# A change to a kernel

A Trainium2 kernel in raw Bass for eight cores. Each change is traced through the code before it is run; then its result is given, and at the end why.

## The inputs

From the reference program:

~~~python
kernel_name = 'mk_audio_tower_d1_tok_aud1d768_r4_ddd79c'
~~~

The reference program's inputs, by name, type and shape, before any split over the cores:

~~~text
x: float32 [8, 120000]
L0_tok_conv_w0: float32 [128, 1, 10]
L0_tok_ln_g0: float32 [128]
L0_tok_ln_b0: float32 [128]
L0_tok_conv_w1: float32 [128, 128, 3]
L0_tok_ln_g1: float32 [128]
L0_tok_ln_b1: float32 [128]
L0_tok_conv_w2: float32 [128, 128, 3]
L0_tok_ln_g2: float32 [128]
L0_tok_ln_b2: float32 [128]
L0_tok_conv_w3: float32 [128, 128, 3]
L0_tok_ln_g3: float32 [128]
L0_tok_ln_b3: float32 [128]
L0_tok_conv_w4: float32 [128, 128, 3]
L0_tok_ln_g4: float32 [128]
L0_tok_ln_b4: float32 [128]
L0_tok_conv_w5: float32 [128, 128, 2]
L0_tok_ln_g5: float32 [128]
L0_tok_ln_b5: float32 [128]
L0_tok_conv_w6: float32 [128, 128, 2]
L0_tok_ln_g6: float32 [128]
L0_tok_ln_b6: float32 [128]
L0_tok_fln_g: float32 [128]
L0_tok_fln_b: float32 [128]
L0_tok_proj_w: float32 [128, 192]
L0_tok_proj_b: float32 [192]
L0_attn_w_qkv: float32 [576, 192]
L0_attn_w_proj: float32 [192, 192]
L0_attn_b_proj: float32 [192]
L0_ffn_gate_weight: float32 [8, 192]
L0_ffn_gate_bias: float32 [8]
L0_ffn_w1: float32 [8, 128, 192]
L0_ffn_w2: float32 [8, 192, 128]
L0_ffn_w3: float32 [8, 128, 192]
L0_ffn_sw1: float32 [128, 192]
L0_ffn_sw2: float32 [192, 128]
L0_ffn_sw3: float32 [128, 192]
~~~

## The kernel

This version passes the check below. Parts that the changes do not touch are left out, as marked.

~~~python
import math
from contextlib import ExitStack
import numpy as np
import concourse.bass as bass
from concourse import mybir
f32 = mybir.dt.float32
f16 = mybir.dt.float16
bf16 = mybir.dt.bfloat16
i32 = mybir.dt.int32
ACT = mybir.ActivationFunctionType
ALU = mybir.AluOpType
AX = mybir.AxisListType
CH = 128
BATCH, POS_ALL = 8, 374
CORES = 8
POS = -(-POS_ALL // CORES)
POS_PAD = POS + 1
# ... lines 18 to 21 left out
LAYER_COLS = [STEP0 >> l for l in range(6)]
STEPS = BATCH * POS_PAD * 64 // STEP0
BN = 6
EPS_SUM = CH * 1e-5
ROOT_CH = math.sqrt(CH)
QUAD, HALF = 4, 2
COLS = 512
XROWS = HALF * TAPS[0] * QUAD
SROWS = 3 * TAPS[0] * QUAD
X_LEN = STEP0 * (STEPS + 2) + 8
FRONT_SIZES = {"mask": XROWS, "chunk_sum": 8, "w0": CH, "w0_rows": QUAD * CH, "take_high": 1}
# ... lines 33 to 38 left out
G0, G1, G2, G3 = range(4)
FIRST = {G0: 1, G1: 1, G2: 1, G3: 2}
LAST = {G0: STEPS, G1: STEPS, G2: STEPS, G3: STEPS + 3}
UNITS = [("L0", 6), ("L0", 7), (G2, 0), (G2, 1), ("L0", 0), ("L0", 1), (G0, 0), ("L0", 2), (G0, 1), ("L0", 3),
         (G1, 0), ("L0", 4), (G1, 1), ("L0", 5), (G3, 0), (G3, 1)]
BEHIND = [1] * 4 + [0] * 12
UNIT = {kind: u for u, kind in enumerate(UNITS)}
BANK = [0, 1, 2, 0, 1, 2, 0, 1, 2, 0, 1, 2, 0, 1, 2, 1]
STAGE = [u % 4 for u in range(16)]
VECTOR_CASTS = [[], [UNIT[G2, 1]], [], [], [UNIT[G3, 0]]]
VECTOR_HIGH = [u for place in VECTOR_CASTS for u in place]
TILES = {G0: [(1, t) for t in range(8)], G1: [(1, t) for t in range(8, 16)],
         G2: [(2, t) for t in range(8)],
         G3: [(3, t) for t in range(4)] + [(4, 0), (4, 1), (5, 0)]}
# ... lines 53 to 60 stand in the diff
EARLY_OPS = 2
TAIL_STEPS = {3: (2, STEPS + 1), 4: (3, STEPS + 2), 5: (4, STEPS + 3)}
HALO_UNIT = [("L0", 7), (G1, 1), (G2, 1), (G3, 0), (G3, 1)]
def first_step(kind):
    return 0 if kind == "L0" else FIRST[kind]
def last_step(kind):
    return STEPS - 1 if kind == "L0" else LAST[kind]
# ... lines 68 to 70 left out
    return layer not in TAIL_STEPS or TAIL_STEPS[layer][0] <= s <= TAIL_STEPS[layer][1]
# ... lines 72 to 75 left out
def unit_active(u, s):
    kind, b = UNITS[u]
    return active(kind, s) if kind == "L0" else bool(half_tiles(kind, s, b))
def half_order(s):
    return (1, 0) if s > STEPS else (0, 1)
def halves(g):
    return [(s, b) for s in range(FIRST[g], LAST[g] + 1) for b in half_order(s) if half_tiles(g, s, b)]
def half_count(g, s, b):
    return halves(g).index((s, b)) + 1 if (s, b) in halves(g) else step_count(g, s)
# ... lines 85 to 88 left out
    return all(active(kind, s) and layer_active(layer, s) for s in (n - 1, n))
def halo_count(layer, n):
    return sum(halo_made(layer, x) for x in range(n + 1))
def in_order(u, s):
    return ORDER.index((u, s)) + 1
def units_at(n):
    units = [u for u in range(16) if unit_active(u, n - BEHIND[u])]
    return units if n <= STEPS else sorted(units, key=lambda u: (UNITS[u] == (G3, 0), u))
ORDER = [(u, n - BEHIND[u]) for n in range(STEPS + 4) for u in units_at(n)]
def vector_high(u, s):
    return u in VECTOR_HIGH or s > STEPS or (UNITS[u], s) == ((G2, 0), STEPS)
def high_count(u, s):
    return sum(vector_high(*x) == vector_high(u, s) for x in ORDER[:in_order(u, s)])
POOL_UNITS = sum(len(units_at(n)) for n in range(STEPS + 1))
# ... lines 103 to 107 left out
def conv_tower(nc, d, keep):
    lasting, gain_s, WH, WL, H5, M, bias, ones, wt, loads, splits = keep
    ident, gains = lasting[:, 0:128], lasting[:, 128:144]
    ctx = ExitStack()
    with ctx:
# ... lines 113 to 124 left out
        W = sb("conv_w", [128, 16, CH])
        Wsum = sb("conv_w_sum", [128, 16])
        w0sum = sb("w0_sum", [TAPS[0], 1])
        w0c = sb("w0_centred", [TAPS[0], CH])
        row_sum = sb("w0_rows_sum", [SROWS, QUAD])
        row_high = sb("w0_rows_high", [SROWS, QUAD, CH], f16)
# ... lines 131 to 135 left out
        Q = sb("window_products", [XROWS, COLS])
        RX = sb("window_scales", [128, 4 * XROWS])
        XHL = sb("windows_high_low", [XROWS, 2, COLS], f16)
        raw = [sb(f"raw_{n}", list(hi.shape)) for n, (_, hi, _) in enumerate(splits)]
        S = sb("windows_stacked", [SROWS, HALF, COLS], f16)
        H = [sb(f"act{l}", [128, 2, LAYER_COLS[l] + 2], f16) for l in range(5)]
# ... lines 142 to 151 left out
        zeros = sb("zeros", [128, 2, 1], f16)
        A = [sb(f"gelu{k}", [128, COLS]) for k in range(4)]
        T = [sb(f"scaled{k}", [128, 8, CH]) for k in range(2)]
        stats = sb("stats", [128, 4, BN])
        roots = {k: [sb(f"rsqrt_{k}_{n}", [128, w]) for n in range(3)] for k, w in (("g", 8), ("x", 32))}
        Y = [ps(f"Y{k}", [128, 8, CH]) for k in range(2)]
        E = [ps(f"E{k}", [128, COLS]) for k in range(3)]
        GB = ps("gram_bank", [128, COLS])
# ... lines 160 to 162 left out
        group_root = {g: root_tiles("g", *((spare, 7 * CH) if g == G3 else (GB, GROUP_ROOT_AT)), 8) for g in range(4)}
# ... lines 164 to 182 left out
        qkv_made = sem("proj_qkv_made")
        bias_cleared = sem("bias_buffers_cleared")
        bias_rounded = sem("bias_high_done")
# ... lines 186 to 210 left out
        gelu_done = sem("gelu_done")
        high_done = {of: sem(f"high_done_{name}") for of, name in ((True, "vector"), (False, "scalar"))}
        low_done = sem("low_done")
        halo = [sem(f"halo{l}") for l in range(5)]
# ... lines 215 to 217 left out
        def every_target(u):
            kind, k = UNITS[u]
            if kind == "L0":
                return [(0, 1 + COLS * k, 0, COLS)]
            if kind == G0:
                return [(1, 1 + COLS * k, 0, COLS)]
            if kind == G1:
                return [(1, 1 + 1024 + COLS * k, 0, COLS)]
            if kind == G2:
                return [(2, 1 + COLS * k, 0, COLS)]
            if k == 0:
                return [(3, 1, 0, COLS)]
            return [(4, 1, 0, 256), (5, None, 256, 128)]
        def act_cols(layer, part, col, n, s):
# ... lines 232 to 237 stand in the diff
            kind, part = UNITS[u]
            reader, at = {"L0": (G0 if part < 4 else G1, s), G0: (G2, s - 1), G1: (G2, s - 1),
                          G2: (G3, s), G3: (G3, s)}[kind]
            if at >= FIRST[reader]:
                half = {G2: 0, G3: 1}.get(kind)
                eng.wait_ge(y_ready[reader], step_count(reader, at) if half is None else half_count(reader, at, half))
            for layer, last in enumerate(HALO_UNIT):
# ... lines 245 to 251 stand in the diff
                    ins = nc.scalar.activation(dst, src, ACT.Copy)
            ins.then_inc(high_done[vector_high(u, s)], 1)
        join_turns = GB[:, 0:2 * 128 + 2]
        join_q = GB[:, 2 * 128 + 2:2 * 128 + 2 + D]
        join_bias_q = Y[1][:].rearrange("p t c -> p (t c)")[0:BROWS, 0:D]
        join_bias_kv = Y[1][:].rearrange("p t c -> p (t c)")[0:BROWS, COLS:COLS + 2 * D]
        join_kv = E[0][:, 0:2 * D]
        def stacked(j, g):
            return 48 * (g + 1 + j)
        def wait_low(eng, u, s):
            n = in_order(u, s)
            if n > POOL_UNITS:
                eng.wait_ge(tail_low, n - POOL_UNITS)
            else:
                eng.wait_ge(low_done, n)
        def keep_halo(eng, layer, n, reader, count):
            if not halo_made(layer, n):
                return
# ... lines 270 to 283 stand in the diff
        def _(sp):
            sp.dma_start(front[:], d["front"]).then_inc(consts_in, 16)
            def load_windows(g):
                for j in range(HALF):
                    for k5 in range(2):
                        p = j * 40 + k5 * 20
                        start = (g + 1) * STEP0 + j * 2048 + k5
                        src = d["x5"][:, start:start + 2048]
                        sp.dma_start(X[p:p + 20, :], src.rearrange("k (q n) -> k q n", q=QUAD)).then_inc(x_in, 16)
# ... lines 293 to 306 left out
            def step(n):
                if n <= STEPS:
                    if n >= 1:
                        sp.wait_ge(e_ready, in_order(UNIT["L0", 7], n - 1))
# ... lines 311 to 313 left out
                sp.wait_ge(e_ready, in_order(UNIT["L0", 3], n))
# ... lines 315 to 317 left out
            later = [(dst, src, join_in) for dst, src in loads[:JOIN_LOADS]]
            later += [(w[row:row + src.shape[0]], src, raw_in) for w, (srcs, _, _) in zip(raw, splits) for row, src in srcs]
            later += [(dst, src, later_in) for dst, src in loads[JOIN_LOADS:]]
            share = -(-len(later) // STEPS)
            for n in range(STEPS + 1):
                step(n)
                for dst, src, done in later[n * share:(n + 1) * share]:
                    sp.dma_start(dst, src).then_inc(done, 16)
            sp.wait_ge(x_in, 64 * (STEPS + 2))
            for j in range(HALF):
                sp.wait_ge(s_in[j], stacked(j, STEPS - 1))
            sp.wait_ge(later_in, 16 * (len(loads) - JOIN_LOADS))
        @block.tensor
        def _(pe):
# ... lines 332 to 344 left out
            def gram_v(g):
                pe.wait_ge(q_ready, g + 2)
                for n in range(4):
                    last = nc.tensor.matmul(GB[:, n * 8:n * 8 + 8], Q[:, n * 128:n * 128 + 128], chunk_sum,
                                            start=True, stop=True)
                last.then_inc(v_ready, 1)
            def gram_r(g):
                pe.wait_ge(rx_ready, g + 2)
                for n in range(4):
                    last = nc.tensor.transpose(GB[0:XROWS, n * 128:n * 128 + 128], RX[:, n * XROWS:(n + 1) * XROWS],
                                               ident[:])
                last.then_inc(r_ready, 1)
# ... lines 357 to 361 left out
            def conv(g, s, first=0, count=8, begins=None):
# ... lines 363 to 371 left out
                if g == G0 and first == 0 and halo_count(0, s - 1):
                    pe.wait_ge(halo[0], halo_count(0, s - 1))
                every = tiles_of(g, s)
                mine = [x for x in every if first <= x[0] < first + count]
                for n, layer, t in mine:
# ... lines 377 to 383 left out
                    src = H[layer - 1]
                    k = 0
                    for tap in range(taps):
                        c = 256 * t + tap
                        for part, wt_part in ((0, WH), (0, WL), (1, WH)):
                            last = nc.tensor.matmul(Y[YPAIR[g]][:, n, :], src[:, part, c:c + 255:2], wt_part[:, w + tap, :],
                                                    start=(k == 0), stop=(k == 3 * taps - 1))
                            k += 1
                    if n == half_tiles(g, s, n // 4)[-1]:
# ... lines 393 to 400 stand in the diff
                if not unit_active(u, s):
                    return
                pe.wait_ge(scaled[g], half_count(g, s, b))
                wait_bank(u, n)
                for place in half_tiles(g, s, b):
                    t = place % 4
                    last = nc.tensor.transpose(E[BANK[u]][:, t * 128:t * 128 + 128], T[YPAIR[g]][:, place, :], ident[:])
                last.then_inc(e_ready, 1)
            def layer0(c, n):
# ... lines 410 to 414 left out
                if s == 0 and c < QUAD:
                    rows = slice(0, SROWS // 3)
                    pe.wait_ge(xhigh, 1)
                    nc.tensor.matmul(E[BANK[u]][:], W0P[rows, c, :], XHL[rows, 0, :], start=True, stop=False)
                    nc.tensor.matmul(E[BANK[u]][:], w0_low[:, c, :], XHL[rows, 0, :], start=False, stop=False)
                    pe.wait_ge(xhl_done, 1)
                    nc.tensor.matmul(E[BANK[u]][:], W0P[rows, c, :], XHL[rows, 1, :], start=False, stop=True).then_inc(e_ready, 1)
# ... lines 422 to 424 left out
                nc.tensor.matmul(E[BANK[u]][:], W0P[:, c % 4, :], S[:, c // 4, :], start=True, stop=True)\
                    .then_inc(e_ready, 1)
            def step(n):
# ... lines 428 to 437 left out
                turn(G2, 0, n)
                if active(G1, n):
                    conv(G1, n, 0, 1)
                turn(G2, 1, n)
# ... lines 442 to 447 left out
                turn(G0, 0, n)
# ... lines 449 to 453 left out
                turn(G0, 1, n)
# ... lines 455 to 461 left out
                turn(G1, 0, n)
                layer0(4, n)
                turn(G1, 1, n)
# ... lines 465 to 469 left out
                turn(G3, 0, n)
# ... lines 471 to 474 left out
                turn(G3, 1, n)
                if active(G2, n):
                    conv(G2, n, 6, 2)
            for n in range(STEPS + 1):
                step(n)
            def turn_projection():
                pe.wait_ge(proj_c, 2)
                pe.wait_ge(xhl_done, STEPS + 1)
                pe.wait_ge(scaled[G2], step_count(G2, STEPS))
                nc.tensor.transpose(join_turns[:, 0:128], Pc[:, 0:128], ident)
                nc.tensor.transpose(join_turns[0:D2, 128:256], Pc[:, 128:D], ident)
                nc.tensor.transpose(join_turns[:, 256:257], pbc[:, 0:128], ident[0:1, 0:1])
                nc.tensor.transpose(join_turns[0:D2, 257:258], pbc[:, 128:D], ident[0:1, 0:1]).then_inc(proj_t, 1)
# ... lines 488 to 496 stand in the diff
            turn(G2, 1, n)
            turn_projection()
# ... lines 499 to 509 stand in the diff
            keep_busy(FILL["layer 4 norm"])
            turn(G3, 1, n)
            keep_busy(FILL["layer 4 gelu"])
            n = STEPS + 3
            conv(G3, n, 4, 3, begins=True)
            keep_busy(FILL["layer 5 norm"])
            turn(G3, 1, n)
            keep_busy(FILL["layer 5 gelu"])
        def rsqrt_ops(tiles, source, n, at=0):
            x, xy, a, y0, xs, y1 = (t[:, at:at + n] for t in tiles)
            v = nc.vector
            yield lambda: v.tensor_scalar(x, source, 0.0, EPS_SUM, ALU.max, ALU.add)
            yield lambda: v.tensor_scalar(y0.bitcast(i32), x.bitcast(i32), -0.5, MAGIC, ALU.mult, ALU.add)
# ... lines 523 to 525 left out
            yield lambda: (v.scalar_tensor_tensor(y0, a, NEWTON1[1], y0, ALU.add, ALU.mult),
                           v.scalar_tensor_tensor(xy, a, NEWTON1[1], xs, ALU.add, ALU.mult))[-1]
            yield lambda: v.scalar_tensor_tensor(a, xy, NEWTON2[0], y0, ALU.mult, ALU.mult)
            yield lambda: v.scalar_tensor_tensor(y1, a, NEWTON2[1], y0, ALU.add, ALU.mult)
        @block.vector
        def _(dve):
            done = [0]
            def chained(ins):
                done[0] += 1
                ins.then_inc(setup, 1)
# ... lines 536 to 538 left out
            chained(nc.vector.tensor_scalar(w0sum[:], w0sum[:], -1.0 / CH, None, ALU.mult))
            nc.vector.tensor_tensor(w0c[:], w0, w0sum[:].to_broadcast([TAPS[0], CH]), ALU.add).then_inc(w0_centred, 1)
            chained(nc.vector.reduce_sum(row_sum[:], w0_rows, AX.X))
            nc.vector.tensor_scalar(row_sum[:], row_sum[:], -1.0 / CH, None, ALU.mult).then_inc(row_mean, 1)
# ... lines 543 to 566 left out
            def gram_scale(g):
                dve.wait_ge(r_ready, g + 2)
                if g == 0:
                    dve.wait_ge(e_ready, in_order(UNIT["L0", QUAD - 1], 0))
# ... lines 571 to 581 left out
            def statistics(g, s, places, links, count):
# ... lines 583 to 591 left out
                dve.wait_ge(links, count[0])
            def scale(g, s, b):
# ... lines 594 to 599 left out
                if before:
                    dve.wait_ge(e_ready, in_order(*before[-1]))
# ... lines 602 to 605 left out
            def first_statistics(g, s):
                dve.wait_ge(y_ready[g], half_count(g, s, 0))
                statistics(g, s, half_tiles(g, s, 0), link[g], norm_links[g])
            def norm(g, s, and_gram=False, begun=False):
                if not begun and half_tiles(g, s, 0):
                    first_statistics(g, s)
                if half_tiles(g, s, 1):
                    dve.wait_ge(y_ready[g], half_count(g, s, 1))
# ... lines 614 to 628 left out
            def norm_half_ops(g, s, b, links, made):
                dve.wait_ge(y_ready[g], half_count(g, s, b))
# ... lines 631 to 645 left out
            nc.vector.tensor_scalar(Wsum[:, rest], Wsum[:, rest], -1.0 / CH, None, ALU.mult).then_inc(mean_ready, 1)
# ... lines 647 to 650 left out
            chained(nc.vector.tensor_scalar(Wsum[:, first], Wsum[:, first], -1.0 / CH, None, ALU.mult))
            chained(nc.vector.tensor_tensor(W[:, first, :], W[:, first, :],
                                            Wsum[:, first].unsqueeze(2).to_broadcast([128, TAPS[1], CH]), ALU.add))
            chained(nc.vector.tensor_copy(WH[:, first, :], W[:, first, :]))
            nc.vector.tensor_tensor(WL[:, first, :], W[:, first, :], WH[:, first, :], ALU.subtract).then_inc(first_weights, 1)
            def step(n):
                if active(G2, n - 1):
                    norm(G2, n - 1, begun=True)
                cast(0, n)
                if active(G0, n):
                    norm(G0, n)
                cast(1, n)
                if active(G1, n):
                    norm(G1, n)
# ... lines 665 to 667 left out
                if active(G3, n):
                    norm(G3, n, active("L0", n))
                elif active("L0", n):
# ... lines 671 to 674 left out
                if active(G2, n) and n < STEPS:
                    first_statistics(G2, n)
                cast(4, n)
            def centre_projection():
                dve.wait_ge(join_in, 16 * JOIN_LOADS)
                for w, mean, centred in ((wt["proj"], p_mean, Pc), (wt["proj_b"], pb_mean, pbc)):
# ... lines 681 to 684 left out
                    nc.vector.tensor_tensor(centred[:], w[:], mean[:].to_broadcast(list(w.shape)), ALU.add).then_inc(proj_c, 1)
                    yield
                out_bias, low = slice(3 * D, 5 * D), slice(32, BROWS)
                chained(nc.vector.tensor_copy(bias[:, out_bias], wt["out_bias"][:]))
                yield
                nc.vector.tensor_tensor(bias[low, out_bias], wt["out_bias"][low, :], bias[low, out_bias], ALU.subtract)
            join = centre_projection()
# ... lines 692 to 701 stand in the diff
                low_half(dve, u, n)
                next(between, None)
            n = STEPS + 1
            for _ in join:
# ... lines 706 to 730 left out
            for cols, row in ((slice(D, 3 * D), join_bias_kv), (slice(0, D), join_bias_q)):
                nc.vector.tensor_tensor(bias[low, cols], row[low], bias[low, cols], ALU.subtract)
            norm(G3, n + 1)
            finish(UNIT[G3, 1], n + 1)
            norm(G3, n + 2)
            finish(UNIT[G3, 1], n + 2)
        @block.scalar
        def _(act):
            act.wait_ge(probe_zero, 1)
            nc.scalar.activation(probe[:, 1:2], probe[:, 0:1], ACT.Gelu)
            act.wait_ge(row_link, 1)
            nc.scalar.activation(row_high[:], w0_rows, ACT.Copy).then_inc(row_link, 1)
            act.wait_ge(w_centred, 1)
            nc.scalar.activation(WH[:, TAPS[1]:, :], W[:, TAPS[1]:, :], ACT.Copy).then_inc(w_high, 1)
            act.wait_ge(lasting_in, 16)
            nc.scalar.activation(gain_s[:], gains[:, 0:8], ACT.Copy, scale=ROOT_CH).then_inc(gains_ready, 1)
            act.wait_ge(gains_ready, 1)
            act.wait_ge(act_zero, 2)
            def gelu(u, n):
# ... lines 750 to 759 stand in the diff
                for u in range(16):
                    if unit_active(u, n - BEHIND[u]):
                        gelu(u, n)
                    v, at = (u - 1, n) if u else (15, n - 1)
                    if v not in VECTOR_HIGH and unit_active(v, at - BEHIND[v]):
                        high_half(act, v, at)
            for n in range(STEPS + 1):
                step(n)
            high_half(act, 15, STEPS)
            def split(n):
                act.wait_ge(raw_in, 16 * sum(len(srcs) for srcs, _, _ in splits))
                for k in SPLIT_STEPS.get(n, []):
                    nc.scalar.activation(splits[k][1][:], raw[k][:], ACT.Copy).then_inc(split_high, 1)
            def keep_projection():
                act.wait_ge(proj_t, 1)
                act.wait_ge(bias_cleared, 3)
                for dst, src in ((PT1[:], join_turns[:, 0:128]), (PT2[:], join_turns[0:D2, 128:256]),
                                 (PB1[:, 0:BROWS:32], join_turns[:, 256:257].to_broadcast([128, 2])),
                                 (PB2[:, 0:BROWS:32], join_turns[0:D2, 257:258].to_broadcast([D2, 2]))):
                    nc.scalar.activation(dst, src, ACT.Copy).then_inc(proj_k, 1)
            for n in range(STEPS + 1, STEPS + 4):
                for u in units_at(n):
# ... lines 782 to 787 stand in the diff
                        high_half(act, u, n)
                if n == STEPS + 1:
                    act.wait_ge(qkv_made, 1)
                    nc.scalar.activation(M[:, 0:D], join_q, ACT.Copy)
                    act.wait_ge(qkv_made, 2)
                    nc.scalar.activation(bias[:, 0:D], join_bias_q, ACT.Copy).then_inc(bias_rounded, 1)
                    act.wait_ge(qkv_made, 3)
                    nc.scalar.activation(bias[:, D:3 * D], join_bias_kv, ACT.Copy).then_inc(bias_rounded, 1)
                    act.wait_ge(qkv_made, 4)
                    nc.scalar.activation(M[:, D:3 * D], join_kv, ACT.Copy)
        @block.gpsimd
        def _(pool):
            nc.gpsimd.memset(probe[:], 0.0).then_inc(probe_zero, 1)
            for layer in range(5):
                nc.gpsimd.memset(H[layer][:, :, 0:1], 0.0)
            nc.gpsimd.memset(H5[:, :, (STEPS + 2) * 128:], 0.0)
            for t, value in ((ones, 1.0), (PB1, 0.0), (PB2, 0.0)):
                nc.gpsimd.memset(t[:], value).then_inc(bias_cleared, 1)
            nc.gpsimd.memset(zeros[:], 0.0).then_inc(act_zero, 2)
            pool.wait_ge(act_zero, 2)
            pool.wait_ge(row_mean, 1)
            nc.gpsimd.tensor_tensor(w0_rows, w0_rows, row_sum[:].unsqueeze(2).to_broadcast([SROWS, QUAD, CH]), ALU.add)\
# ... lines 810 to 816 left out
            nc.gpsimd.tensor_tensor(row_high[:], row_high[:], take_high.unsqueeze(2).to_broadcast([SROWS, QUAD, CH]),
                                    ALU.mult).then_inc(row_link, 1)
            pool.wait_ge(row_link, 4)
            nc.gpsimd.tensor_tensor(W0P[:], w0_rows, row_high[:], ALU.add).then_inc(w0_stacked, 1)
            rest = slice(TAPS[1], 16)
            pool.wait_ge(mean_ready, 1)
            nc.gpsimd.tensor_tensor(W[:, rest, :], W[:, rest, :], Wsum[:, rest].unsqueeze(2).to_broadcast([128, 16 - TAPS[1], CH]),
                                    ALU.add).then_inc(w_centred, 1)
            pool.wait_ge(w_high, 1)
            nc.gpsimd.tensor_tensor(WL[:, rest, :], W[:, rest, :], WH[:, rest, :], ALU.subtract).then_inc(weights_ready, 1)
            def step(n):
                for u in units_at(n):
                    kind = UNITS[u]
                    if kind == ("L0", 0):
                        keep_halo(pool, 0, n, G0, step_count(G0, n))
                    if kind == (G0, 0):
                        keep_halo(pool, 1, n, G2, step_count(G2, n - 1))
                    if kind == (G3, 0):
                        keep_halo(pool, 2, n, G3, step_count(G3, n))
                        keep_halo(pool, 3, n, G3, step_count(G3, n))
                    if kind == (G3, 1):
                        keep_halo(pool, 4, n, G3, step_count(G3, n))
                    low_half(pool, u, n)
            for n in range(STEPS + 1):
# ... lines 841 to 850 left out
GPOS = POS_PAD // GROUPS
TOK = BATCH * GPOS
NTOK = GROUPS * TOK
# ... lines 854 to 857 left out
CHUNKS = HEADS // CHUNK
# ... lines 859 to 861 left out
VV_BANKS = [2, 3, 1]
# ... lines 863 to 866 left out
QT_AT, QW_AT, QL_AT, MIX_AT, OVER_AT = 8, 9, 9, 11, 11
# ... lines 868 to 886 left out
def tokens_part(nc, keep, wt, out, S, link, out_left):
    lasting, gain_s, WH, WL, H5, M, bias, ones = keep
    ident, gains = lasting[:, 0:128], lasting[:, 128:144]
    ctx = ExitStack()
    with ctx:
        def sb(name, shape, dt=f32):
            return ctx.enter_context(nc.sbuf_tensor(name, shape, dt))
        B = [ctx.enter_context(nc.psum_tensor(f"bank{k}", [128, COLS], f32)) for k in range(8)]
# ... lines 895 to 909 left out
        Q = sb("queries", [GPOS, GROUPS, HEADS, SLOT])
# ... lines 911 to 916 left out
        VT = [sb(f"values_turned{k}", [128, VTILES, NTOK], f16) for k in range(2)]
# ... lines 918 to 921 left out
        P = [sb(f"weights_turned_{name}", [TOK, GROUPS, HEADS, TOK], f16) for name in ("high", "low")]
# ... lines 923 to 929 left out
        YS = sb("y_rest", [128, NTOK], f16)
# ... lines 931 to 962 left out
                eng.wait_ge(S["hid_low_v"], VECTOR_UL.index(n) + 1)
            else:
                eng.wait_ge(S["hid_low"], n + 1)
        def pair(banks, g):
# ... lines 967 to 975 stand in the diff
                last.then_inc(sem_, 1)
            for g in range(GROUPS):
                k = 0
                for tap in range(TAPS[6]):
                    c = 257 + 2 * TOK * g + tap
                    for part, w in ((0, WH), (0, WL), (1, WH)):
                        last = nc.tensor.matmul(B[0][:, g_cols(g)], H5[:, part, c:c + 2 * TOK - 1:2], w[:, 14 + tap, :],
                                                start=(k == 0), stop=(k == 5))
                        k += 1
            last.then_inc(S["y6"], 1)
            keep_warm(FILL["layer 6 norm"])
            pe.wait_ge(S["t6"], 1)
            turn(lambda g: TA[:, g, :], 2, 128, S["e6"])
            keep_warm(FILL["layer 6 gelu"])
            pe.wait_ge(S["h6"], 1)
            for g in range(GROUPS):
                last = nc.tensor.transpose(B[3][:, g_cols(g)], h6[:, g_cols(g)], ident[:])
            last.then_inc(S["fl_in"], 1)
            keep_warm(FILL["last norm"])
# ... lines 995 to 1020 left out
            for c in range(CHUNKS):
                turn(lambda g: K[:, g, CHUNK * c:CHUNK * (c + 1), :].rearrange("p h d -> p (h d)"), c, 128, S["kt"])
            pe.wait_ge(S["q_s"], GROUPS)
            for g in range(GROUPS):
                for c in range(CHUNKS):
                    n = g * CHUNKS + c
                    last = nc.tensor.transpose(B[7][:, n * GPOS:(n + 1) * GPOS],
                                               Q[:, g, CHUNK * c:CHUNK * (c + 1), :].rearrange("p h d -> p (h d)"),
                                               ident[0:GPOS, 0:GPOS])
            last.then_inc(S["qt"], 1)
            def query_scores(bank, chunks):
                rows = 64 * len(chunks)
                nc.tensor.matmul(B[bank][0:rows, 0:NTOK], near_l[:, 0:rows], near_r[:], start=True, stop=False)
                for c in chunks:
                    r = 64 * (c % 2)
                    for g in range(GROUPS):
                        last = nc.tensor.matmul(B[bank][r:r + 64, g_cols(g)],
                                                QB[:, g * CHUNKS + c, :, :].rearrange("p h q -> p (h q)"),
                                                KT[c][:, g_cols(g)], start=False, stop=(g == GROUPS - 1))
                last.then_inc(S["s0"], 1)
            again(2)
            pe.wait_ge(S["kt_s"], CHUNKS)
            for k in range(2):
# ... lines 1044 to 1046 left out
                for p, bank in enumerate(TURN_BANKS[k]):
                    if k and p:
                        pe.wait_ge(S["vt_v"], p)
                    for c in range(2):
                        for g in range(GROUPS):
                            last = nc.tensor.transpose(B16[bank][:, c * NTOK + g * TOK:c * NTOK + (g + 1) * TOK],
                                                       VN[k][:, g, 4 * p + 2 * c:4 * p + 2 * c + 2, :].rearrange("p h d -> p (h d)"), ident16[:])
                    last.then_inc(S["vt"], 1)
            def vv_scores(n):
                g, half, third = UNITS_VV[n]
                bank = VV_BANKS[n % len(VV_BANKS)]
# ... lines 1058 to 1063 left out
                for k in range(3):
                    c = 3 * third + k
                    last = nc.tensor.matmul(B[bank][:, k * TOK:(k + 1) * TOK], VT[0][rows, c, g_cols(g)], VT[1][rows, c, g_cols(g)],
                                            start=True, stop=True)
                last.then_inc(S["vv"], 1)
# ... lines 1069 to 1074 left out
            def mix(g):
# ... lines 1076 to 1081 left out
                for h in range(HEADS):
# ... lines 1083 to 1085 left out
                    last = nc.tensor.matmul(o, P[1][:, g, h, :], vhl[:, 0, g, h, :], start=False, stop=True)
                last.then_inc(S["av"], 1)
            for n in range(len(UNITS_VV)):
                vv_scores(n)
                for k, chunks in enumerate(((0, 1), (2,))):
                    if n == QS_AT[k]:
                        pe.wait_ge(S["qb"], CHUNK)
                        query_scores(6 + k, chunks)
                if n == QT_AT:
# ... lines 1095 to 1100 stand in the diff
                    pe.wait_ge(S["ex"], len(UNITS_VV))
                nc.tensor.transpose(B[MIXED_BANKS[g]][:, 0:TOK], O[:, g, 0:128], ident).then_inc(S["ot"], 1)
                nc.tensor.transpose(B[MIXED_BANKS[g]][0:D2, TOK:2 * TOK], O[:, g, 128:D], ident).then_inc(S["ot"], 1)
            def out_proj(g):
                pe.wait_ge(S["ot_s"], 2 * (g + 1))
# ... lines 1106 to 1115 left out
            keep_warm(FILL["experts norm"])
            for g in range(GROUPS):
                pe.wait_ge(S["xn"], g + 1)
                for bank, width, cols in zip(NORMED_BANKS[g // 2], (128, D2), (slice(0, 128), slice(128, D))):
                    nc.tensor.transpose(B[bank][0:width, g_cols(g % 2)], xn[:, g, cols], ident).then_inc(S["yt"], 1)
            keep_warm(FILL["experts input"])
            pe.wait_ge(S["yl"], 4)
            for g in range(GROUPS):
# ... lines 1124 to 1129 left out
                last = nc.tensor.matmul(o, YS[0:D2, c], wt["gatebl"][:], start=False, stop=True)
            last.then_inc(S["gate"], 1)
            def hidden(n):
                e = EXPERT_ORDER[n]
                for bank, w, done, free in ((n % 2, "w1", "f1", "silu"), (2 + n % 2, "w3", "f3", "gated")):
                    if n >= 2:
                        pe.wait_ge(S[free], n - 1)
                    o = B[bank][:, 0:NTOK]
# ... lines 1138 to 1142 left out
            def expert_out(n):
# ... lines 1144 to 1146 left out
                elif n == 1:
                    pe.wait_ge(S["sig"], 1)
                elif n == NFE - 1:
# ... lines 1150 to 1170 left out
        def _(act):
            A = nc.scalar.activation
            act.wait_ge(S["e6"], 1)
            A(h6[:].rearrange("c (g b j) -> c b g j", g=GROUPS, b=BATCH),
              B[2][:, 0:NTOK].rearrange("c (b g j) -> c b g j", g=GROUPS, b=BATCH), ACT.Gelu, scale=gain_s[:, 6:7], bias=gains[:, 14:15]).then_inc(S["h6"], 1)
            for g in range(GROUPS):
                act.wait_ge(S["fl_e"], g + 1)
                A(z[:, g_cols(g)], B[FINAL_BANKS[g]][:, 0:TOK], ACT.Identity, scale=gain_s[:, 7:8], bias=gains[:, 15:16]).then_inc(S["z"], 1)
            act.wait_ge(S["tiny"], 1)
            A(tiny[:, 1:2], tiny[:, 0:1], ACT.Exp)
            for bank, some in ((3, slice(0, 2)), (2, slice(2, 3))):
                act.wait_ge(S["qkv"], some.stop)
                o = B[bank][:, 0:(some.stop - some.start) * D].rearrange("p (g c) -> p g c", c=D)
                A(v2[:, some, :], o, ACT.Square).then_inc(S["square"], 1)
                A(raw[:, some, :], o, ACT.Copy).then_inc(S["v_raw"], 1)
# ... lines 1186 to 1196 left out
            A(KT[0][:], B[0][:, 0:NTOK], ACT.Copy).then_inc(S["kt_s"], 1)
            act.wait_ge(S["vn_f"], 1)
            A(VN[0][:].rearrange("p g h d -> p (g h) d")[:, :, HD:2 * HD], vn[:], ACT.Copy).then_inc(S["vn_h"], 1)
            for c in range(1, CHUNKS):
                act.wait_ge(S["kt"], c + 1)
                A(KT[c][:], B[c][:, 0:NTOK], ACT.Copy).then_inc(S["kt_s"], 1)
# ... lines 1203 to 1206 left out
            for k, p in VT_SCALAR:
                act.wait_ge(S["vt"], 3 * k + p + 1)
                A(VT[k][:, 2 * p:2 * p + 2, :], turned_values(k, p), ACT.Copy).then_inc(S["vt_s"], 1)
            for n in range(len(UNITS_VV)):
# ... lines 1211 to 1214 left out
                scores = B[VV_BANKS[n % len(VV_BANKS)]][:, 0:NTOK].rearrange("p (c q) -> p c q", c=CHUNKS)[:, :, GPOS:]
                if n in SCALAR_HIGH:
                    A(unit_weights(0, n), scores, ACT.Exp, scale=0.25).then_inc(S["p_high_a"], 1)
                A(Pf[n % len(Pf)], scores, ACT.Exp, scale=0.25).then_inc(S["ex"], 1)
                for k, rows in enumerate((128, 64)):
                    if n == QX_AT[k]:
                        act.wait_ge(S["s0in"], k + 1)
                        A(S0[0:rows, k, :], S0[0:rows, k, :], ACT.Exp, scale=0.25).then_inc(S["ex0"], 1)
                if n == QW_AT:
                    for g in range(GROUPS):
                        act.wait_ge(S["p0t"], max(g + 1, 2))
                        A(P[0][:, g, :, 0:GPOS], query_weights_turned(g), ACT.Copy).then_inc(S["p0_high"], 1)
            A(tiny[:, 1:2], tiny[:, 0:1], ACT.Sigmoid)
            for g in range(GROUPS):
                act.wait_ge(S["ot"], 2 * (g + 1))
                A(XT1[:, g_cols(g)], B[MIXED_BANKS[g]][:, 0:TOK], ACT.Copy).then_inc(S["ot_s"], 1)
                A(XT2[:, g_cols(g)], B[MIXED_BANKS[g]][0:D2, TOK:2 * TOK], ACT.Copy).then_inc(S["ot_s"], 1)
            for n, some in enumerate((slice(0, 2), slice(2, 3))):
                cols, wide = slice(some.start * TOK, some.stop * TOK), slice(0, (some.stop - some.start) * TOK)
                act.wait_ge(S["yt"], 2 * some.stop)
                A(YH[:, cols], B[NORMED_BANKS[n][0]][:, wide], ACT.Copy).then_inc(S["yh"], 1)
                A(YS[0:D2, cols], B[NORMED_BANKS[n][1]][0:D2, wide], ACT.Copy).then_inc(S["yh"], 1)
            act.wait_ge(S["xn"], GROUPS)
            for n, some in enumerate((slice(0, 2), slice(2, 3))):
                A(h0[:, some, :], B[KEPT[n]][:, 0:(some.stop - some.start) * D].rearrange("p (g d) -> p g d", d=D), ACT.Copy).then_inc(S["h0"], 1)
            act.wait_ge(S["gate"], 1)
            A(sc[:], B[6][:, 0:GROUPS * EXPERTS].rearrange("p (g e) -> p g e", g=GROUPS), ACT.Sigmoid).then_inc(S["sig"], 1)
            for n in range(NFE):
# ... lines 1243 to 1245 left out
                A(sl[n % 2][:], B[n % 2][:, 0:NTOK], ACT.Silu).then_inc(S["silu"], 1)
        @block.vector
        def _(dve):
            v = nc.vector
            count = [0]
            def chained(ins):
                count[0] += 1
                ins.then_inc(link, 1)
                dve.wait_ge(link, count[0])
            def rsqrt(spare, source, n, low=None, eps=None, factor=1.0, dst=None, done=None):
                bank, at = spare
# ... lines 1257 to 1268 left out
                last = v.scalar_tensor_tensor(y1, a, NEWTON2[1] * factor, y0, ALU.add, ALU.mult)
                chained(last) if done is None else last.then_inc(done, 1)
# ... lines 1271 to 1281 left out
            v.tensor_tensor(TA[:], B[0][:, 0:NTOK].rearrange("p (g c) -> p g c", g=GROUPS),
                            r[:, 0:GROUPS].unsqueeze(2).to_broadcast([TOK, GROUPS, CH]), ALU.mult).then_inc(S["t6"], 1)
# ... lines 1284 to 1333 left out
            def query_softmax(k):
                rows = (128, 64)[k]
                dve.wait_ge(S["s0"], k + 1)
                scores = B[6 + k][0:rows, 0:NTOK].rearrange("p (g k) -> p g k", g=GROUPS)
# ... lines 1338 to 1359 left out
            def normed_low(n, some):
                cols, wide = slice(some.start * TOK, some.stop * TOK), slice(0, (some.stop - some.start) * TOK)
                dve.wait_ge(S["yh"], 2 * n + 1)
                v.tensor_tensor(YL[:, cols], B[NORMED_BANKS[n][0]][:, wide], YH[:, cols], ALU.subtract).then_inc(S["yl"], 1)
                dve.wait_ge(S["yh"], 2 * n + 2)
                v.tensor_tensor(YS[D2:128, cols], B[NORMED_BANKS[n][1]][0:D2, wide], YS[0:D2, cols], ALU.subtract).then_inc(S["yl"], 1)
# ... lines 1366 to 1385 left out
            def add_expert(n):
                e = EXPERT_ORDER[n]
                for g in range(GROUPS):
                    dve.wait_ge(S["fo"], GROUPS * n + max(g + 1, 2))
                    if n:
                        dve.wait_ge(S["acc"], GROUPS * (n - 1) + g + 1)
                        ins = v.scalar_tensor_tensor(h0[:, g, :], pair(out_banks(n), g), cw[:, g, e:e + 1], h0[:, g, :],
                                                     ALU.mult, ALU.add)
                    else:
                        ins = v.tensor_tensor(h0[:, g, :], pair(out_banks(0), g), h0[:, g, :], ALU.add)
                    ins.then_inc(S["acc"], 1)
# ... lines 1397 to 1432 left out
        def _(pool):
# ... lines 1434 to 1437 left out
            for k in range(2):
                nc.gpsimd.tensor_tensor(VN[k][:].rearrange("p g h d -> p (g h) d")[:, :, 3 * HD:],
                                        wt["near_v"][:, k * GPOS:(k + 1) * GPOS].unsqueeze(1).to_broadcast([TOK, GROUPS * HEADS, GPOS]),
                                        no_bias[:].unsqueeze(1).to_broadcast([TOK, GROUPS * HEADS, GPOS]), ALU.add).then_inc(S["mask"], 1)
# ... lines 1442 to 1476 left out
def audio_tower(nc, d, out):
    ctx = ExitStack()
    with ctx:
        def sb(name, shape, dt=f32):
            return ctx.enter_context(nc.sbuf_tensor(name, shape, dt))
        S = {n: ctx.enter_context(nc.semaphore("s_" + n)) for n in TOKEN_SIGNALS}
# ... lines 1483 to 1486 left out
        WH = sb("conv_w_high", [128, 16, CH], f16)
        WL = sb("conv_w_low", [128, 16, CH], f16)
        M = sb("proj_qkv", [128, 3 * D])
# ... lines 1490 to 1493 left out
        src = {
# ... lines 1495 to 1540 left out
    both = lambda a, b, axes: np.concatenate([f(n + a), f(n + b)[None]], axis=0).transpose(axes)
# ... lines 1542 to 1549 left out
    earlier = np.tril(np.ones((EXPERTS, EXPERTS), np.float32), -1).reshape(1, -1)
# ... lines 1551 to 1576 left out
~~~

## The check

Each version is built for the chip and then run in the instruction-level simulator with its race detector on. The run must end, and the outputs must be finite and agree with the reference within bounds. A version can fail by a data race, a semaphore race, a deadlock, NaN or inf, wrong values, a read of memory that it has not written, or a refusal by the build. The simulator fills memory that was never written with NaN and refuses most reads of bytes that still belong to an earlier tile.

## Change 1, to the kernel above

~~~diff
--- before.py
+++ after.py
@@ -53,8 +53,8 @@
 YPAIR = {G0: 0, G1: 1, G3: 0, G2: 1}
 SPLIT_STEPS = {STEPS + 1: [0, 1, 2, 3, 4], STEPS + 2: [5, 6]}
 JOIN_STEP, JOIN_GROUPS, JOIN_AT = 2, (G0, G1), (2,)
-FILL = {"layer 3 gelu": 8, "layer 4 norm": 6, "layer 4 gelu": 6, "layer 5 norm": 6, "layer 5 gelu": 6,
-        "layer 6 norm": 10, "layer 6 gelu": 2, "last norm": 12, "experts norm": 8, "experts input": 4}
+FILL = {"layer 3 norm": 5, "layer 3 gelu": 4, "layer 4 norm": 12, "layer 4 gelu": 9, "layer 5 norm": 11, "layer 5 gelu": 6,
+        "layer 6 norm": 13, "layer 6 gelu": 3, "last norm": 12, "scores": 3, "experts norm": 11, "experts input": 4}
 GRAM_OPS, GRAM_FROM = 7, 3
 GROUP_ROOT_AT = 480
 G1_LINKS = 2 + GRAM_OPS
@@ -232,6 +232,8 @@
             if layer < 5:
                 return H[layer][:, part, col:col + n]
             return H[5][:, part, (s - 2) * 128:(s - 2) * 128 + 128]
+        def gelu_place(u, n):
+            return (E[BANK[u]] if n > STEPS else A[STAGE[u]])[:]
         def high_half(eng, u, n):
             s = n - BEHIND[u]
             eng.wait_ge(gelu_done, in_order(u, s))
@@ -245,7 +247,7 @@
                 if (kind, part) == last and halo_made(layer, s):
                     eng.wait_ge(halo[layer], halo_count(layer, s))
             for layer, col, c, cols in unit_target(u, s):
-                dst, src = act_cols(layer, 0, col, cols, s), A[STAGE[u]][:, c:c + cols]
+                dst, src = act_cols(layer, 0, col, cols, s), gelu_place(u, n)[:, c:c + cols]
                 if vector_high(u, s):
                     ins = nc.vector.tensor_copy(dst, src)
                 else:
@@ -270,14 +272,17 @@
             eng.wait_ge(y_ready[reader], count)
             wait_low(eng, UNIT[HALO_UNIT[layer]], n - 1)
             last = LAYER_COLS[layer]
-            (nc.vector if n > STEPS else nc.gpsimd).tensor_tensor(
-                H[layer][:, :, 0:1], H[layer][:, :, last:last + 1], zeros[:], ALU.add).then_inc(halo[layer], 1)
+            if n > STEPS:
+                ins = nc.scalar.activation(H[layer][:, :, 0:1], H[layer][:, :, last:last + 1], ACT.Copy)
+            else:
+                ins = nc.gpsimd.tensor_tensor(H[layer][:, :, 0:1], H[layer][:, :, last:last + 1], zeros[:], ALU.add)
+            ins.then_inc(halo[layer], 1)
         def low_half(eng, u, n):
             s = n - BEHIND[u]
             eng.wait_ge(high_done[vector_high(u, s)], high_count(u, s))
             ops, done = (nc.vector, tail_low) if n > STEPS else (nc.gpsimd, low_done)
             for layer, col, c, cols in unit_target(u, s):
-                ins = ops.tensor_tensor(act_cols(layer, 1, col, cols, s), A[STAGE[u]][:, c:c + cols],
+                ins = ops.tensor_tensor(act_cols(layer, 1, col, cols, s), gelu_place(u, n)[:, c:c + cols],
                                         act_cols(layer, 0, col, cols, s), ALU.subtract)
             ins.then_inc(done, 1)
         @block.sync
@@ -393,8 +398,10 @@
                         last.then_inc(y_ready[g], 1)
             def wait_bank(u, n):
                 prev = previous_user(BANK, u, n)
-                if prev:
-                    pe.wait_ge(gelu_done, in_order(prev[0], prev[1]))
+                if prev and in_order(*prev) > POOL_UNITS:
+                    wait_low(pe, *prev)
+                elif prev:
+                    pe.wait_ge(gelu_done, in_order(*prev))
             def turn(g, b, n):
                 u = UNIT[g, b]
                 s = n - BEHIND[u]
@@ -488,9 +495,9 @@
             def with_qkv(dst, w1, w2, cols):
                 nc.tensor.matmul(dst, w1[:], wt["qkv1"][:, cols], start=True, stop=False)
                 nc.tensor.matmul(dst, w2[:], wt["qkv2"][:, cols], start=False, stop=True).then_inc(qkv_made, 1)
-            def keep_busy(count):
+            def keep_busy(count, dst=Y[0][:, 0:4, :].rearrange("p t c -> p (t c)")):
                 for _ in range(count):
-                    nc.tensor.matmul(Y[0][:, 0:4, :].rearrange("p t c -> p (t c)"), WH[:, 0, :], WH[:, 0:COLS // CH, :].rearrange("p t c -> p (t c)"), start=True, stop=True)
+                    nc.tensor.matmul(dst, WH[:, 0, :], WH[:, 0:COLS // CH, :].rearrange("p t c -> p (t c)"), start=True, stop=True)
             n = STEPS + 1
             conv(G3, n, 4, 3, begins=True)
             turn(G2, 0, n)
@@ -499,11 +506,12 @@
             pe.wait_ge(proj_k, 4)
             with_qkv(join_q, PT1, PT2, slice(0, D))
             conv(G3, n, 0, 4)
+            turn(G3, 1, n)
             with_qkv(join_bias_q, PB1, PB2, slice(0, D))
-            turn(G3, 1, n)
             with_qkv(join_bias_kv, PB1, PB2, slice(D, 3 * D))
+            keep_busy(FILL["layer 3 norm"], E[0][:])
+            turn(G3, 0, n)
             with_qkv(join_kv, PT1, PT2, slice(D, 3 * D))
-            turn(G3, 0, n)
             keep_busy(FILL["layer 3 gelu"])
             n = STEPS + 2
             conv(G3, n, 4, 3, begins=True)
@@ -692,10 +700,6 @@
             for n in range(STEPS + 1):
                 step(n)
             def finish(u, n, between=iter(())):
-                if UNITS[u] == (G3, 0):
-                    keep_halo(dve, 3, n, G3, half_count(G3, n, 1))
-                if UNITS[u] == (G3, 1):
-                    keep_halo(dve, 4, n, G3, half_count(G3, n, 1))
                 if vector_high(u, n - BEHIND[u]):
                     high_half(dve, u, n)
                     next(between, None)
@@ -750,10 +754,10 @@
                 s = n - BEHIND[u]
                 act.wait_ge(e_ready, in_order(u, s))
                 prev = previous_user(STAGE, u, n)
-                if prev:
+                if prev and n <= STEPS:
                     wait_low(act, prev[0], prev[1])
                 for layer, _, c, cols in unit_target(u, s):
-                    ins = nc.scalar.activation(A[STAGE[u]][:, c:c + cols], E[BANK[u]][:, c:c + cols], ACT.Gelu,
+                    ins = nc.scalar.activation(gelu_place(u, n)[:, c:c + cols], E[BANK[u]][:, c:c + cols], ACT.Gelu,
                                                scale=gain_s[:, layer:layer + 1], bias=gains[:, 8 + layer:9 + layer])
                 ins.then_inc(gelu_done, 1)
             def step(n):
@@ -782,6 +786,8 @@
                     if UNITS[u] == (G3, 1):
                         if n == STEPS + 1:
                             keep_projection()
+                            keep_halo(act, 3, n, G3, half_count(G3, n, 1))
+                        keep_halo(act, 4, n, G3, half_count(G3, n, 1))
                         split(n)
                     gelu(u, n)
                     if not vector_high(u, n - BEHIND[u]):
@@ -967,9 +973,9 @@
             return B[banks[g // 2]][:, g % 2 * D:g % 2 * D + D]
         @block.tensor
         def _(pe):
-            def keep_warm(count):
+            def keep_warm(count, bank=7):
                 for _ in range(count):
-                    nc.tensor.matmul(B[7][:], WH[:, 0, :], WH[:, 0:COLS // CH, :].rearrange("p t c -> p (t c)"), start=True, stop=True)
+                    nc.tensor.matmul(B[bank][:], WH[:, 0, :], WH[:, 0:COLS // CH, :].rearrange("p t c -> p (t c)"), start=True, stop=True)
             def turn(src, bank, width, sem_):
                 for g in range(GROUPS):
                     last = nc.tensor.transpose(B[bank][0:width, g_cols(g)], src(g), ident[:])
@@ -1095,6 +1101,8 @@
                     query_weights_turn()
                 if n == MIX_AT:
                     mix(0)
+                else:
+                    keep_warm(FILL["scores"], 0 if n < QT_AT else 6)
             def mixed_turn(g):
                 pe.wait_ge(S["o"], g + 1)
                 if g == GROUPS - 1:
~~~

### Trace

1. Hunks in diff order.
- `FILL`: new counts, new keys "layer 3 norm" (5) and "scores" (3).
- `gelu_place(u, n)`: `E[BANK[u]]` in PSUM when n > STEPS, else `A[STAGE[u]]`.
- `high_half`, `low_half`: source becomes `gelu_place`.
- `keep_halo`: the tail copy moves from Vector to Scalar (`activation` Copy), semaphore `halo[layer]`.
- `wait_bank`: waits on `tail_low` for tail predecessors, else on `gelu_done`.
- `keep_busy` gets `dst`; `turn(G3, 1, n)` moves ahead of `with_qkv(join_bias_q)`; fillers into `E[0]`, then `turn(G3, 0, n)`, then `with_qkv(join_kv)`.
- `finish` loses both `keep_halo` calls; the Scalar tail gains them.
- `gelu`: the wait on `previous_user(STAGE)` only for n <= STEPS; output goes in place.
- `keep_warm` gets `bank`; the vv loop adds 3 fillers into bank 0 or 6 when n is not `MIX_AT`.

2. Tail order. With BEHIND = [1]*4 + [0]*12, units at n = STEPS+1 are those active: u=2 (G2,0) and u=3 (G2,1) at s = STEPS, u=14 (G3,0), u=15 (G3,1). The sort key puts (G3,0) last: 2, 3, 15, 14. u=0,1 are L0 with s = STEPS, inactive. Banks: u2 -> 2, u3 -> 0, u15 -> 1, u14 -> 2. At STEPS+2 and STEPS+3 only u15 -> bank 1. POOL_UNITS counts n <= STEPS, so the tail positions are POOL_UNITS+1..+6.

3. Gelu in place. `nc.scalar.activation(gelu_place(u, n)...)` reads and writes the same fp32 PSUM region. ScalarE may read and write PSUM, and 4-byte dtypes are legal. Unit 15 has two targets, columns 0:256 and 256:384, disjoint. Elementwise with identical addresses, so no element is overwritten before its own read.

4. Does Vector read only one PSUM operand in `low_half`? The `tensor_tensor` takes the E source and the SBUF fp16 `act_cols`; one PSUM input. Good. Pool never gets n > STEPS, since `ops` is Vector there and Pool's `step` runs n to STEPS, so no GpSimd PSUM operand arises. But does Pool process a unit whose A was written for n <= STEPS and Vector at another n? `high_half(act, 15, STEPS)` runs after the steps with n = STEPS, so it reads `A`; the gelu for it ran at n = STEPS, also `A`. Consistent. VECTOR units at n = STEPS go through `cast(place, n)`, with n within the steps. UNITS[u] (G2,0) at s = STEPS has n = STEPS+1, handled by `finish`. Consistent.

5. Cross-engine order in a bank. High by Scalar: `high_half` waits `gelu_done`, then reads E. Low by Vector waits `high_done`. Is the Scalar high read of E concurrent with the Vector low? `vector_high` is true for s > STEPS, for (G2,0) at STEPS, and for u in VECTOR_HIGH (u3 and u14). u2: vector; u3 = (G2,1): vector; u15 at s = STEPS+1: vector; u14: vector. So all tail highs are on Vector and the Scalar gelu is complete by then. The bank is touched by Vector alone after gelu. Same-engine high then low: low waits `high_done` with `high_count`. Good.

6. Bank reuse by PE. Old predecessor: u2 at n = STEPS+1, bank 2. Its previous user is at n = STEPS, in bank 2: u14 at STEPS. `in_order` <= POOL_UNITS, so it waits on `gelu_done`; that gelu wrote `A`, so the bank is free after it. u3, bank 0, predecessor u12 (0) at STEPS or whichever is active; (G1,1) is active at STEPS. Same branch. u15, bank 1: previous user in bank 1 is u15 at STEPS (BANK[15] = 1), same branch. u14, bank 2: the previous user is u2 at STEPS+1, in order POOL_UNITS+1. `wait_low(pe, 2, ...)` waits `tail_low >= 1`. The helper's second item must be s; `wait_low(act, prev[0], prev[1])` and `in_order(prev[0], prev[1])` use the same pair, so the form holds. Does `previous_user` walk the tail in ORDER? Its body is left out. If it goes by ORDER, u14's predecessor is u2.

7. Next, u15 at STEPS+2: predecessor u15 at STEPS+1, position POOL_UNITS+3, so `tail_low >= 3`. Does PE need that for progress anyway? Conv G3 at STEPS+2 reads H from these lows. No cycle: Vector's low for u15 depends on gelu 15, which depends on `e_ready` already sent.

8. New fillers `keep_busy(5, E[0][:])`. E[0] holds u3's gelu'd data (bank 0), written by Scalar at n = STEPS+1 and read by Vector for high and low. The fillers write E[0] after `with_qkv(join_bias_kv)`. What has PE waited for by then? `conv(G3, n, 0, 4)` for layer 3 at s = STEPS+1 reads H[2], which comes from G2 at s = STEPS, units u2 and u3 low halves. TILES[G3] (3, t), t = 0..3, with src columns c = 256t.., so t = 2, 3 read columns 512..1024, that is u3's columns 513 up, both parts. So the conv must wait on u3's low, `tail_low >= 2`. The waits are in left out lines (377 to 383), but the same data dependence exists; u3's low write was its last read of E[0]. The old code likewise wrote `join_kv = E[0]` here, but with gelu source A; then `gelu_done` sufficed. Before the fillers, PE is behind u3's low through conv. Since the high and low parts are both read by `src[:, part]`, the low wait is needed for the conv itself. The first printed turn, `turn(G3, 1, n)`, comes after conv too.

9. `join_kv` in E[0] after the fillers: both are PE writes, in issue order, and `start=True` on the qkv matmul clears the bits. `turn(G3, 0, n)` between them goes to E[2]. Fine. M's read waits `qkv_made, 4`; the increments keep their order: join_q, join_bias_q, join_bias_kv, join_kv = 1, 2, 3, 4. Scalar waits 2 for bias_q, 3 for bias_kv, 4 for kv. Unchanged.

10. `join_bias_q` is in Y[1] rows 0:BROWS, columns 0:D. Y[1] was G2's output; G3 uses Y[0]. Moving `turn(G3, 1, n)` earlier does not touch Y[1]; `T[0]` is its source. Scaled order: `turn(G3,1)` waits `scaled[G3] >= half_count(G3, n, 1)`. `half_order` puts b=1 first for s > STEPS, so this is the earlier count. The norm on Vector depends on y_ready of conv, which precedes. Does Vector, between here and the scale, wait on `qkv_made` or `bias_rounded`? Lines 706 to 730 are left out; the subtraction from `row[low]` comes after them. The Scalar side: u15 gelu, u14 gelu, then the join copies wait qkv_made. PE's `turn(G3, 0, n)` waits `scaled[G3]` full and `tail_low >= 1`; Vector's scale for half 0 waits y_ready, from PE before. `with_qkv(join_kv)` moves after `turn(G3,0)`; does Scalar or Vector need qkv_made 4 before scaling? Only Scalar waits for it, after gelu of u14. No cycle in printed lines.

11. `keep_halo` on Scalar. Scalar's tail loop: units 2, 3, 15, 14 at STEPS+1. At u=15: `keep_projection()`, then `keep_halo(act, 3, n, G3, half_count(G3, n, 1))`, then halo 4. It waits `y_ready[G3] >= half_count(G3, STEPS+1, 1)`, and `wait_low(eng, UNIT[HALO_UNIT[3]] = 14, STEPS)`; that Pool low of u14 at STEPS needs Vector's high (u14), earlier. Is y_ready of half 1 enough before overwriting H[3][:, :, 0:1]? H[3] is read by layer 4 tiles, (4,0),(4,1), places 4, 5, which are half 1. Yes. H[4] is read by layer 5, place 6, half 1. Yes. The count was identical before.

12. Are there further waits of high or low on halo? `high_half` for the unit waits `halo[layer] >= halo_count` when (kind, part) == last. For u14 (layer 3): halo[3] made at Scalar's u15 turn, ahead of Vector's `finish(UNIT[G3,0])`. For u15 (layer 4), halo[4]: issued just before `gelu(u15)`. Vector's high of u15 waits on halo[4] and gelu. Scalar's halo waits y_ready from PE conv half 1, issued first at `conv(G3, n, 4, 3, begins=True)`, and `keep_projection` waits proj_t, from `turn_projection`, before `pe.wait_ge(proj_k, 4)`. No cycle: proj_t needs `scaled[G2]`, proj_c, xhl_done. At STEPS+2: halo 4 waits low of u15 at n-1 = STEPS+1, `tail_low >= 3`; Vector's finish(u15, STEPS+1) needs gelu 15, done earlier on Scalar. At STEPS+2, layer 3 halo: TAIL_STEPS[3] = (2, STEPS+1), so none was needed. Layer 4: (3, STEPS+2), halo at STEPS+3 is skipped by `halo_made`. Good.

13. Does a halo read race with the same engine's writes? Copy of column 256 into column 0: the writes come from Pool or Vector, waited for by `wait_low`; the high column is covered because low waits high. At STEPS+1, H[4] last column was written at s = STEPS by u15 with high by `high_half(act, 15, STEPS)`. Covered transitively by low_done. The readers of column 0: conv at STEPS+2 reads halo[4] directly or through the low; high of u15 waits halo[4], and low waits high, so conv is covered.

14. Does the halo's removed addition of zeros change values? Copy of fp16 through fp32 is exact. Scalar [128, 2, 1] operands are legal.

15. The removed STAGE wait: tail gelus no longer write A, so nothing needs it. But Scalar's tail gelu writing E bank: the PE transposes waited in `wait_bank`, so the gelu only follows `e_ready`. Does another engine touch the same bank meanwhile? E[1] at STEPS+1: previous u15 gelu at STEPS read E[1], complete. `keep_busy` default writes Y[0][:, 0:4], not E. "layer 4 norm" 12 fillers write the Y[0] bank of places 0..3 after all 0..3 are scaled: `turn(G3, 0, n)` waited for scaled half 0. The fillers "layer 3 gelu" come after. Closed.

16. PSUM at the hand-over. Phase two's B banks map over Y, E, GB after the tower's context closes; whether an end barrier separates them is in left out lines. Tail E reads by Vector end with `finish(UNIT[G3, 1], n + 2)`, before layer 6, which reads H5 that they write. A low of u15 at STEPS+3 also feeds layer 6.

17. Token part fillers: `keep_warm(3, 0 if n < QT_AT else 6)`. QT_AT = 8, MIX_AT = 11. NTOK = GROUPS*TOK: POS_PAD = 48; S0 has rows 128 and 64, `query_scores(6 + k, chunks)`. UNITS_VV has GROUPS*2*... entries; `UNITS_VV[n]` is (g, half, third). Bank 0 for n = 0..7: who holds bank 0? `turn(K ..., c, ...)` writes banks 0, 1, 2; Scalar's `A(KT[0][:], B[0]...)` increments kt_s, and PE waits `kt_s, CHUNKS` before the values turns. `TURN_BANKS[k]` uses banks unseen. If bank 0 is among TURN_BANKS, its copy to VT must end before n = 0; the vv_scores waits are in left out lines 1058 to 1063. VT[0][rows, c] is read at n = 0 with c = 3*third+k, so third 0 needs VT columns 0..2 and third 1 columns 3..5. At n = 0 only part of VT need be ready. With VT tiles 2*p..2*p+1 from turn bank p, the tiles of p = 2 are not read at n = 0. Whether that bank is 0 is hidden.

18. Bank 6 for n >= 8, except 11. `query_scores(6 + k, chunks)` is issued at `QS_AT[k]` into banks 6 and 7, and Vector's `query_softmax(k)` reads `B[6 + k]` after s0. At n = QT_AT = 8, `query_weights_turn()` waits for exponentials of S0, which Vector made from bank 6. S0 exponentials exist only after both softmax reads of banks 6 and 7. So bank 6 is consumed before the first bank 6 filler, unless `query_weights_turn` writes its own result to bank 6. QW_AT = 9 has Scalar read `query_weights_turned(g)` and QL_AT = 9 the low. Their bank is hidden (lines 1203 and earlier). TURN and Q: bank 7 held `qt`. In the loop at n = 8 the filler is attached to `if n == MIX_AT ... else`, after query_weights_turn.

19. `mix(0)` and later mixes write banks hidden in lines 1083 to 1085; the fillers run before mix(0) at n = 8, 9, 10. The choice of 0 before and 6 after QT_AT, rather than the default 7, fits an arrangement in which bank 0 is taken from QT_AT on and bank 7 is held by qt or scores. Not decidable from printed lines.

20. Weighing. The tower rearrangement closes: every PSUM in-place step is ordered by gelu_done, high_done, tail_low. The riskiest printed access is the filler into E[0] while Vector may still read u3's gelu; it closes through `conv(G3, n, 0, 4)`, whose operands are u3's high and low halves. The remaining doubt is the "scores" filler in banks 0 and 6, whose other users are left out. No printed line shows a conflict. The forecast is a pass, with a PSUM race in the scores fillers as the main alternative.

Verdict before the run: it passes the check (chance of passing: 70 in 100).

### Result

The version passed the check. It also gave the right result on a Trainium2 chip.

## Why change 1 passed

A near version failed with a data race:

~~~text
PsumBankConflict: PSUM bank conflict (core 0): Activation READ(Y1) and the earlier PE WRITE(Y1) both use PSUM bank 3, partitions 0-31, and nothing orders them: the earlier instruction is PE instruction #1950 and engine Activation is only synchronized with PE instructions through #1944.
Prior Instruction I-2472 :  PE Matmult out=[dt.float32@Y1_set+512:[[1024, 128], [1, 512]]] in=[dt.float16@conv_w_high_set:[[2048, 128], [1, 512]], dt.float16@conv_w_high_set:[[2048, 128], [1, 128]]] start_tensor_calc=True stop_tensor_calc=True tile_size=(128, 128) tile_position=(0, 0) 
[cut]
~~~

From that version to this one:

~~~diff
--- before.py
+++ after.py
@@ -496,7 +496,7 @@
                 nc.tensor.matmul(dst, w1[:], wt["qkv1"][:, cols], start=True, stop=False)
                 nc.tensor.matmul(dst, w2[:], wt["qkv2"][:, cols], start=False, stop=True).then_inc(qkv_made, 1)
-            def keep_busy(count):
+            def keep_busy(count, dst=Y[0][:, 0:4, :].rearrange("p t c -> p (t c)")):
                 for _ in range(count):
-                    nc.tensor.matmul(Y[1][:, 4:8, :].rearrange("p t c -> p (t c)"), WH[:, 0, :], WH[:, 0:COLS // CH, :].rearrange("p t c -> p (t c)"), start=True, stop=True)
+                    nc.tensor.matmul(dst, WH[:, 0, :], WH[:, 0:COLS // CH, :].rearrange("p t c -> p (t c)"), start=True, stop=True)
             n = STEPS + 1
             conv(G3, n, 4, 3, begins=True)
@@ -510,5 +510,5 @@
             with_qkv(join_bias_q, PB1, PB2, slice(0, D))
             with_qkv(join_bias_kv, PB1, PB2, slice(D, 3 * D))
-            keep_busy(FILL["layer 3 norm"])
+            keep_busy(FILL["layer 3 norm"], E[0][:])
             turn(G3, 0, n)
             with_qkv(join_kv, PT1, PT2, slice(D, 3 * D))
~~~

The new fillers run while several PSUM banks still hold unread values, so their destination matters most. After `with_qkv(join_bias_kv, PB1, PB2, slice(D, 3 * D))`, the second half of `Y[1]` holds `join_bias_kv`. Scalar copies it after `act.wait_ge(qkv_made, 3)`, and no printed wait holds the fillers that directly follow for that copy.

The near version's `keep_busy` wrote `Y[1][:, 4:8, :]`. Its message names `Y1_set+512`, operands from `conv_w_high`, and a Scalar read in bank 3 that is synchronized only through PE #1944 against write #1950. The read is likely the `join_bias_kv` copy. The message does not say which filler call #1950 belongs to. The PSUM page gives the rule: two engines must not access one bank and quadrant at the same time, reads included.

This version uses `keep_busy(FILL["layer 3 norm"], E[0][:])` before `turn(G3, 0, n)`. `E[0]` last held the activations of unit 3, (G2, 1). The layer 3 convolution reads their high and low halves, so it must follow Vector's last read of that bank; its waits are left out. `join_kv` is written to `E[0]` afterwards on the same engine, and Scalar reads it only after `act.wait_ge(qkv_made, 4)`. The later fillers use the default `Y[0][:, 0:4, :]`. They follow `turn(G3, 0, n)`, whose wait on `scaled[g]` shows that bank consumed.

The trace in hindsight. The forecast was right. Steps 8, 9 and 15 decided it for the tower fillers: the new `E[0]` destination, `join_kv` after it, and `Y[0]` only after scaling. The trace never noted that the fillers must also avoid `join_bias_kv` in `Y[1]`.

Step 8 is false in "The first printed turn, `turn(G3, 1, n)`": `turn(G2, 0, n)` comes first, after `conv(G3, n, 4, 3, begins=True)`. Step 13 is false in "Copy of column 256 into column 0" for the layer 3 halo: the column is `LAYER_COLS[layer]`, 512 for layer 3 and 256 only for layer 4.

Steps 6, 8, 10 and 16 to 19 met left-out lines; the bank users in 17 to 19 were partly guessed. The pass leaves no reported conflict in banks 0 and 6.

To carry over. When dummy matmuls are added or redirected in a PSUM-tight section, check for each call which values the destination bank still holds and which wait proves their last read by another engine is over.
